# Rebalancing of the per-row finishing work in both passes: base assembly, x reload, scaling of g, and the G layout for a wider second-pass matmul

A Trainium2 kernel in raw Bass, reviewed for correctness before it was run.

## The reference

~~~python
import numpy as np
import jax
import jax.numpy as jnp
def _softmax(x, axis=-1):
    return jax.nn.softmax(x, axis=axis)
def _gelu(x):
    return jax.nn.gelu(x, approximate=True)
def _silu(x):
    return jax.nn.silu(x)
def _sigmoid(x):
    return jax.nn.sigmoid(x)
def _layernorm(x, axis=-1, eps=1e-05):
    m = jnp.mean(x, axis=axis, keepdims=True)
    v = jnp.var(x, axis=axis, keepdims=True)
    return (x - m) / jnp.sqrt(v + eps)
def _scatter_add(tgt, idx, src, axis=0):
    return tgt.at[idx].add(src)
def _segment_sum(src, seg, n):
    return jax.ops.segment_sum(src, seg, n)
kernel_name = 'mk_adj_preln_d1_adj_r2_415518'
def setup_inputs(seed: int=0):
    np.random.seed(seed)
    _w = jnp.asarray
    def _rec_inputs():
        import jax
        import jax.numpy as jnp
        _gk = jax.random.key(seed)
        x = -0.0005207 + 1.001 * jax.random.normal(jax.random.fold_in(_gk, 1), (8192, 256), jnp.float32)
        _a = jax.random.bernoulli(jax.random.fold_in(_gk, 2), 0.000976562, (8192, 8192))
        _a = jnp.logical_or(_a, jnp.eye(8192, dtype=bool))
        _af = _a.astype(jnp.float32)
        _af = _af * jax.random.uniform(jax.random.fold_in(_gk, 3), (8192, 8192), jnp.float32, 0.05, 1)
        adj = _af
        return (x, adj)
    x, adj = _rec_inputs()
    def _L0_gnn_setup():
        import jax, jax.numpy as jnp
        import numpy as np
        N = 2048
        IN_F = 256
        OUT_F = 256
        key = jax.random.key(seed)
        k1, k2, k3, k4 = jax.random.split(key, 4)
        x = jax.random.normal(k1, (N, IN_F), dtype=jnp.float32)
        adj = jax.random.uniform(k2, (N, N), dtype=jnp.float32)
        bound = 1.0 / np.sqrt(IN_F)
        W = jax.random.uniform(k3, (OUT_F, IN_F), minval=-bound, maxval=bound, dtype=jnp.float32)
        b = jax.random.uniform(k4, (OUT_F,), minval=-bound, maxval=bound, dtype=jnp.float32)
        return {'x': x, 'adj': adj, 'W': W, 'b': b}
    _L0_gnn_all = _L0_gnn_setup()
    _L0_gnn_in = {k: v for k, v in _L0_gnn_all.items() if k in ('W', 'b')}
    del _L0_gnn_all
    return {'x': x, 'adj': adj, 'L0_gnn_W': _L0_gnn_in['W'], 'L0_gnn_b': _L0_gnn_in['b']}
def reference(x, adj, L0_gnn_W, L0_gnn_b):
    import jax
    import jax.numpy as jnp
    def _L0_gnn_ref(x, adj, W, b):
        import jax, jax.numpy as jnp
        import numpy as np
        N = 2048
        IN_F = 256
        OUT_F = 256
        adj_hat = adj + jnp.eye(adj.shape[0], dtype=adj.dtype)
        d = 1.0 / jnp.sqrt(adj_hat.sum(axis=1))
        norm_adj = d[:, None] * adj_hat * d[None, :]
        h = norm_adj @ x
        return h @ W.T + b
    h = jnp.maximum(_layernorm(x, axis=-1), 0.0)
    x = x + _L0_gnn_ref(h, adj, L0_gnn_W, L0_gnn_b)
    return x
_drawn_inputs = setup_inputs
def setup_inputs(seed=0):
    import zlib
    import numpy as np
    out = dict(_drawn_inputs(seed))
    spreads = {}
    factors = {}
    for name, (base, spread) in spreads.items():
        noise = np.random.default_rng([zlib.crc32(name.encode()), seed]).standard_normal(out[name].shape)
        drawn = base * np.exp(spread * noise) if base else spread * noise
        out[name] = jnp.asarray(drawn.astype(out[name].dtype))
    for name, factor in factors.items():
        out[name] = (out[name] * factor).astype(out[name].dtype)
    return out
~~~

## The kernel before

This version passed the check below.

~~~python
from contextlib import ExitStack
import concourse.bass as bass
from concourse import mybir
P = 128
N = 8192
F = 256
R = 512
C = R // P
BLOCKS = N // R
GROUP = 4
GROUPS = BLOCKS // GROUP
BODY = 4
AHEAD = C * BODY
ROW_BODIES = BLOCKS // BODY
LN_EPS = 1e-5
GW = 2 * F + 2
SUMMED = F + 2
SUM4, MIX4, MUL4 = "NNNN", "TNTN", "TTTT"
PASS1_LOOPS = [[(SUM4, 2), (SUM4, 2)], [(MIX4, 1), (MIX4, 1), (SUM4, 2)],
               [(MIX4, 2), (MIX4, 2)], [(MIX4, 2), (MUL4, 2)]]
class Phase:
    def __init__(self, second, group, loops, bodies_before, t_before, rows_before, acc_before):
        self.second, self.group, self.loops = second, group, loops
        self.row0 = GROUP * group
        self.bodies = sum(n for _, n in loops)
        self.t_units = sum(kind.count("T") * n for kind, n in loops)
        self.n_units = sum(kind.count("N") * n for kind, n in loops)
        self.t_first = GROUP * group if second else 0
        self.n_first = GROUP * group
        self.bodies_before, self.t_before = bodies_before, t_before
        self.rows_before, self.acc_before = rows_before, acc_before
    def loop(self, k, row):
        found = []
        for j in (range(1) if k == 0 else range(1, len(self.loops))):
            before = self.loops[:j]
            found.append((*self.loops[j], self.bodies_before + self.bodies * row + sum(n for _, n in before),
                          sum(n * what.count("T") for what, n in before),
                          sum(n * what.count("N") for what, n in before)))
        return found
    def at(self, row):
        return self.row0 + row
def phases():
    found, bodies, t, rows, acc = [], 0, 0, 0, 0
    plans = [(False, g, PASS1_LOOPS[g]) for g in range(GROUPS)]
    plans += [(True, g, [(MUL4, 1), (MUL4, GROUPS - g - 1)][:GROUPS - g]) for g in range(GROUPS)]
    for second, g, loops in plans:
        ph = Phase(second, g, loops, bodies, t, rows, acc)
        found.append(ph)
        bodies += GROUP * ph.bodies
        t += GROUP * ph.t_units
        rows += GROUP
        acc += GROUP if ph.t_units else 0
    return found
def each_row(eng, plan, step):
    for ph, behind in zip(plan, [*plan[1:], None]):
        with eng.Fori(0, GROUP - 1) as row:
            step(ph, row, ph, row + 1)
        step(ph, GROUP - 1, behind, 0)
def gnn_kernel(nc, x_rows, adj_t, adj_n, w_t, bias, out_rows):
    f32, f32r = mybir.dt.float32, mybir.dt.float32r
    ALU, ACT, AX = mybir.AluOpType, mybir.ActivationFunctionType, mybir.AxisListType.X
    PHASES = phases()
    FIRST, SECOND = PHASES[:GROUPS], PHASES[GROUPS:]
    base_dram = nc.dram_tensor("base_dram", (BLOCKS, P, C, F), f32)
    ctx = ExitStack()
    with ctx:
        def sb(name, shape, dt=f32):
            return ctx.enter_context(nc.sbuf_tensor(name, shape, dt))
        def pb(name, shape):
            return ctx.enter_context(nc.psum_tensor(name, shape, f32))
        def sem(name):
            return ctx.enter_context(nc.semaphore(name))
        G = sb("G", [P, N // P, GW], f32r)
        raw = [sb(f"raw{s}", [P, C, R]) for s in range(BODY)]
        a_hi = sb("a_hi", [P, C, R], f32r)
        a_lo = sb("a_lo", [P, C, R], f32r)
        wt = sb("wt", [P, 2, F])
        bias_all = sb("bias_all", [P, F])
        ident = sb("ident", [P, P])
        zeros = sb("zeros", [P, P], f32r)
        minus_half = sb("minus_half", [P, C])
        x_in = sb("x_in", [P, C, F])
        x_bias = sb("x_bias", [P, C, F])
        h = sb("h", [P, C, F])
        h_t = sb("h_t", [P, 2, R])
        stats = sb("stats", [P, C, 6])
        meanvar = sb("meanvar", [P, C, 2])
        var_eps = sb("var_eps", [P, C])
        rstd = sb("rstd", [P, C])
        newton = sb("newton", [P, C])
        sums = sb("sums", [P, C, BLOCKS])
        total = sb("total", [P, C])
        d_row = sb("d_row", [P, C])
        d_all = sb("d_all", [P, N // P])
        part = sb("part", [P, C, SUMMED])
        g_all = sb("g_all", [P, C, F])
        base_in = x_in
        scaled = h
        result = g_all
        acc = pb("acc", [P, 2 * C, 512])
        tr_ps = acc[:, C:C + 2, :]
        g_ps = acc[:, C + 2:C + 4, :]
        raw_in = [sem(f"raw_in{s}") for s in range(BODY)]
        act_done = sem("act_done")
        dve_done = sem("dve_done")
        tile_used = sem("tile_used")
        const_in = sem("const_in")
        ident0 = sem("ident0")
        const_ready = sem("const_ready")
        x_here = sem("x_here")
        x_free = sem("x_free")
        stats_ready = sem("stats_ready")
        pool_step = sem("pool_step")
        h_ready = sem("h_ready")
        tr_ready = sem("tr_ready")
        ht_ready = sem("ht_ready")
        g_ready = sem("g_ready")
        g_used = sem("g_used")
        act_sums = sem("act_sums")
        sums_free = sem("sums_free")
        total_ready = sem("total_ready")
        d_ready = sem("d_ready")
        stats_step = sem("stats_step")
        g_added = sem("g_added")
        G_ready = sem("G_ready")
        base_ready = sem("base_ready")
        base_stored = sem("base_stored")
        base_here = sem("base_here")
        acc_free = sem("acc_free")
        scaled_ready = sem("scaled_ready")
        out_ready = sem("out_ready")
        out_stored = sem("out_stored")
        pool_gate = sem("pool_gate")
        dve_gate = sem("dve_gate")
        def gate(eng, signal):
            eng.sem_inc(signal, 1)
        block = ctx.enter_context(nc.Block())
        @block.sync
        def _(sp):
            sp.dma_start(wt[:, :, :], w_t).then_inc(const_in, 16)
            sp.dma_start(bias_all[:, :], bias[0:1, :].broadcast_to([P, F])).then_inc(const_in, 16)
            def load(ph, row, kind, body, t0, n0, i):
                t, n = t0 + i * kind.count("T"), n0 + i * kind.count("N")
                for s, what in enumerate(kind):
                    unit = BODY * body + s
                    sp.wait_ge(act_done, C * unit + C)
                    sp.wait_ge(dve_done, C * unit + C)
                    if what == "T":
                        src = adj_t[bass.ds(ph.at(row), 1), bass.ds(ph.t_first + t, 1), :, :, :]
                        t = t + 1
                    else:
                        src = adj_n[bass.ds(ph.at(row), 1), bass.ds(ph.n_first + n, 1), :, :, :]
                        n = n + 1
                    sp.dma_start(raw[s][:, :, :], src.rearrange("a b p c j -> (a b p) c j")).then_inc(raw_in[s], 16)
            for ph in PHASES:
                with sp.Fori(0, GROUP) as row:
                    if not ph.second:
                        sp.wait_ge(x_free, ph.at(row) + 1)
                        sp.dma_start(x_in[:, :, :], x_rows[bass.ds(ph.at(row), 1), :, :, :].rearrange(
                            "a p c f -> (a p) c f")).then_inc(x_here, 16)
                    for k in range(2):
                        for kind, count, body, t0, n0 in ph.loop(k, row):
                            with sp.Fori(0, count) as i:
                                load(ph, row, kind, body + i, t0, n0, i)
        @block.gpsimd
        def _(pool):
            pool.memset(ident[:, :], 0.0).then_inc(ident0, 1)
            pool.memset(minus_half[:, :], -0.5)
            pool.memset(zeros[:, :].bitcast(f32), 0.0)
            pool.memset(G[:, :, F:F + 2].bitcast(f32), 1.0)
            pool.wait_ge(ident0, 1)
            pool.affine_select(out=ident[:, :], in_=ident[:, :], compare_op=ALU.not_equal, fill=1.0, base=0,
                               pattern=[[-1, P]], channel_multiplier=1).then_inc(const_ready, 1)
            pool.wait_ge(const_ready, 1)
            pool.wait_ge(const_in, 32)
            NORM_STEPS, ROW_STEPS = 6, 10
            def rsqrt(step, out, v):
                step(pool.tensor_tensor(out, v, minus_half[:, :], ALU.pow))
                step(pool.tensor_tensor(newton[:, :], out, out, ALU.mult))
                step(pool.tensor_tensor(newton[:, :], newton[:, :], v, ALU.mult))
                step(pool.tensor_scalar(newton[:, :], newton[:, :], -0.5, 1.5, ALU.mult, ALU.add))
                return pool.tensor_tensor(out, out, newton[:, :], ALU.mult)
            bias_c = bias_all[:, :].rearrange("p (a f) -> p a f", a=1).broadcast_to([P, C, F])
            def normalise(at, step, first_one=False):
                pool.wait_ge(stats_ready, at + 1)
                gate(pool, pool_gate)
                step(pool.tensor_scalar(var_eps[:, :], meanvar[:, :, 1], LN_EPS, None, ALU.add))
                step(rsqrt(step, rstd[:, :], var_eps[:, :]))
                if not first_one:
                    pool.wait_ge(tr_ready, at)
                    gate(pool, pool_gate)
                for c in range(C):
                    last = pool.tensor_scalar(h[:, c, :], x_in[:, c, :], meanvar[:, c, 0:1], rstd[:, c:c + 1],
                                              ALU.subtract, ALU.mult)
                last.then_inc(h_ready, 1)
            def add_bias():
                pool.tensor_tensor(x_bias[:, :, :], x_in[:, :, :], bias_c, ALU.add).then_inc(x_free, 1)
            def first(ph, row, behind, row_behind):
                done = [0]
                at = ph.at(row)
                def step(ins):
                    done[0] += 1
                    ins.then_inc(pool_step, 1)
                    pool.wait_ge(pool_step, NORM_STEPS + at * ROW_STEPS + done[0])
                    gate(pool, pool_gate)
                pool.wait_ge(total_ready, at + 1)
                rsqrt(step, d_row[:, :], total[:, :]).then_inc(d_ready, 1)
                if not behind.second:
                    normalise(behind.at(row_behind), step)
                pool.wait_ge(base_ready, at + 1)
                gate(pool, pool_gate)
                pool.dma_start(base_dram[bass.ds(at, 1), :, :, :].rearrange("a p c f -> (a p) c f"),
                               x_bias[:, :, :]).then_inc(base_stored, 16)
                pool.wait_ge(base_stored, 16 * at + 16)
                if not behind.second:
                    add_bias()
                    assert done[0] == ROW_STEPS
            def second(ph, row, behind, row_behind):
                at = ph.at(row)
                pool.wait_ge(out_ready, at + 1)
                gate(pool, pool_gate)
                pool.dma_start(base_in[:, :, :], base_dram[bass.ds(at, 1), :, :, :].rearrange(
                    "a p c f -> (a p) c f")).then_inc(base_here, 16)
                pool.wait_ge(out_ready, at + 2)
                gate(pool, pool_gate)
                pool.dma_start(out_rows[bass.ds(at, 1), :, :, :].rearrange("a p c f -> (a p) c f"),
                               result[:, :, :]).then_inc(out_stored, 16)
                pool.wait_ge(out_stored, 16 * at + 16)
            at_start = [0]
            def start_step(ins):
                at_start[0] += 1
                ins.then_inc(pool_step, 1)
                pool.wait_ge(pool_step, at_start[0])
            normalise(0, start_step, True)
            add_bias()
            assert at_start[0] == NORM_STEPS
            each_row(pool, PHASES, lambda ph, *rest: (second if ph.second else first)(ph, *rest))
        @block.scalar
        def _(act):
            act.sem_inc(act_done, AHEAD)
            def units(ph, row, kind, body, t0, n0, i):
                t = ph.t_before + ph.t_units * row + t0 + i * kind.count("T")
                n = n0 + i * kind.count("N")
                for s, what in enumerate(kind):
                    act.wait_ge(raw_in[s], 16 * (body + 1))
                    if what == "T":
                        for b in range(C):
                            act.wait_ge(tile_used, C * t + b + 1)
                            nc.scalar.copy(a_hi[:, b, :], raw[s][:, b, :]).then_inc(act_done, 1)
                        t = t + 1
                    else:
                        for c in range(C // 2):
                            nc.scalar.activation(raw[s][:, c, :], raw[s][:, c, :], ACT.Copy,
                                                 accum_out=sums[:, c, bass.ds(n, 1)]).then_inc(act_done, 2)
                        n = n + 1
            def loops(ph, row, k):
                for kind, count, body, t0, n0 in ph.loop(k, row):
                    if k == 0 and not ph.second:
                        act.wait_ge(sums_free, ph.at(row) + 1)
                    with act.Fori(0, count) as i:
                        units(ph, row, kind, body + i, t0, n0, i)
            def step(ph, row, behind, row_behind):
                at = ph.at(row)
                loops(ph, row, 1)
                if not ph.second:
                    act.wait_ge(tr_ready, at + 1)
                    nc.scalar.activation(h_t[:, 0, :], tr_ps[:, 0, :], ACT.Relu)
                    nc.scalar.activation(h_t[:, 1, :], tr_ps[:, 1, :], ACT.Relu).then_inc(ht_ready, 1)
                if behind:
                    loops(behind, row_behind, 0)
                if ph.second:
                    act.wait_ge(tile_used, C * (ph.t_before + ph.t_units * (row + 1)) + C)
                    act.wait_ge(out_ready, at + 1)
                    for c in range(C):
                        nc.scalar.activation(scaled[:, c, :], acc[:, bass.ds(C * (row % 2) + c, 1), F:2 * F], ACT.Copy,
                                             scale=d_all[:, bass.ds(C * at + c, 1)]).then_inc(scaled_ready, 1)
            loops(PHASES[0], 0, 0)
            each_row(act, PHASES, step)
        @block.vector
        def _(dve):
            dve.sem_inc(dve_done, AHEAD)
            dve.sem_inc(acc_free, C)
            for buffer_free in (x_free, g_used, sums_free, out_ready):
                dve.sem_inc(buffer_free, 1)
            def units(ph, row, kind, body, t0, n0, i):
                n = n0 + i * kind.count("N")
                for s, what in enumerate(kind):
                    if what == "T":
                        for b in range(C):
                            dve.wait_ge(act_done, AHEAD + C * (BODY * body + s) + b + 1)
                            nc.vector.tensor_tensor(a_lo[:, b, :], raw[s][:, b, :], a_hi[:, b, :].bitcast(f32),
                                                    ALU.subtract).then_inc(dve_done, 1)
                    else:
                        dve.wait_ge(raw_in[s], 16 * (body + 1))
                        nc.vector.tensor_reduce(sums[:, C // 2:C, bass.ds(n, 1)], raw[s][:, C // 2:C, :], AX,
                                                ALU.add).then_inc(dve_done, C)
                        n = n + 1
            def loops(ph, row, k):
                for kind, count, body, t0, n0 in ph.loop(k, row):
                    with dve.Fori(0, count) as i:
                        units(ph, row, kind, body + i, t0, n0, i)
            def statistics(at):
                dve.wait_ge(x_here, 16 * at + 16)
                for c in range(C):
                    last = nc.vector.bn_stats(stats[:, c, :], x_in[:, c, :])
                last.then_inc(stats_step, 1)
                dve.wait_ge(stats_step, at + 1)
                gate(dve, dve_gate)
                for c in range(C):
                    last = nc.vector.bn_aggr(meanvar[:, c, :], stats[:, c, :])
                last.then_inc(stats_ready, 1)
            def row_sums(ph, row):
                row_done = AHEAD + C * BODY * (ph.bodies_before + ph.bodies * (row + 1))
                dve.wait_ge(act_done, row_done)
                dve.wait_ge(dve_done, row_done)
                nc.vector.tensor_reduce(total[:, :], sums[:, :, 0:ph.n_units], AX, ALU.add).then_inc(sums_free, 1)
                dve.wait_ge(sums_free, ph.at(row) + 2)
                if ph.t_units:
                    dve.wait_ge(tile_used, C * (ph.t_before + ph.t_units * (row + 1)) + C)
                    for c in range(C):
                        nc.vector.tensor_copy(part[:, c, :], acc[:, c, 0:SUMMED]).then_inc(acc_free, 1)
                    dve.wait_ge(acc_free, C * (ph.acc_before + row + 2))
                    nc.vector.scalar_tensor_tensor(out=total[:, :], in0=part[:, :, F], scalar=1.0, in1=total[:, :],
                                                   op0=ALU.add, op1=ALU.add).then_inc(total_ready, 1)
                else:
                    nc.vector.tensor_scalar(total[:, :], total[:, :], 1.0, None, ALU.add).then_inc(total_ready, 1)
            def finish_first(ph, row):
                at = ph.at(row)
                dve.wait_ge(d_ready, at + 1)
                nc.vector.tensor_copy(d_all[:, bass.ds(C * at, C)], d_row[:, :])
                dve.wait_ge(g_ready, at + 1)
                for c in range(C):
                    g_c = g_ps[:, c // 2, F * (c % 2):F * (c % 2) + F]
                    nc.vector.tensor_scalar(g_all[:, c, :], g_c, d_row[:, c:c + 1], None, ALU.mult)
                    last = nc.vector.tensor_scalar(G[:, bass.ds(C * at + c, 1), 0:F], g_c, d_row[:, c:c + 1], None, ALU.mult)
                last.then_inc(g_used, 1)
                dve.wait_ge(g_used, at + 2)
                nc.vector.tensor_tensor(G[:, bass.ds(C * at, C), F + 2:GW], g_all[:, :, :],
                                        G[:, bass.ds(C * at, C), 0:F].bitcast(f32), ALU.subtract).then_inc(G_ready, 1)
                if ph.t_units:
                    nc.vector.tensor_tensor(g_all[:, :, :], g_all[:, :, :], part[:, :, 0:F], ALU.add).then_inc(g_added, 1)
                    dve.wait_ge(g_added, ph.acc_before + row + 1)
                dve.wait_ge(x_free, at + 2)
                for c in range(C):
                    last = nc.vector.scalar_tensor_tensor(out=x_bias[:, c, :], in0=g_all[:, c, :],
                                                          scalar=d_row[:, c:c + 1], in1=x_bias[:, c, :],
                                                          op0=ALU.mult, op1=ALU.add)
                last.then_inc(base_ready, 1)
            def finish_second(ph, row):
                at = ph.at(row)
                dve.wait_ge(base_here, 16 * at + 16)
                for c in range(C):
                    dve.wait_ge(scaled_ready, C * at + c + 1)
                    nc.vector.scalar_tensor_tensor(out=scaled[:, c, :], in0=acc[:, bass.ds(C * (row % 2) + c, 1), 0:F],
                                                   scalar=d_all[:, bass.ds(C * at + c, 1)], in1=scaled[:, c, :],
                                                   op0=ALU.mult, op1=ALU.add).then_inc(acc_free, 1)
                dve.wait_ge(acc_free, C * (ph.acc_before + row + 2))
                nc.vector.tensor_tensor(result[:, :, :], scaled[:, :, :], base_in[:, :, :],
                                        ALU.add).then_inc(out_ready, 1)
            def step(ph, row, behind, row_behind):
                loops(ph, row, 1)
                if not ph.second:
                    row_sums(ph, row)
                    if not behind.second:
                        statistics(behind.at(row_behind))
                if behind:
                    loops(behind, row_behind, 0)
                (finish_second if ph.second else finish_first)(ph, row)
            statistics(0)
            loops(PHASES[0], 0, 0)
            each_row(dve, PHASES, step)
        @block.tensor
        def _(pe):
            pe.sem_inc(tile_used, C)
            pe.wait_ge(const_ready, 1)
            pe.wait_ge(const_in, 32)
            def mm(out, stationary, moving, start=False):
                return nc.tensor.matmul(out, stationary, moving, start=start, stop=False, skip_group_check=True)
            def open_banks(bank, freed):
                for c in range(C):
                    pe.wait_ge(acc_free, freed + c + 1)
                    mm(acc[:, bank + c, 0:2], zeros[:, :], zeros[:, 0:2], start=True)
            def products(ph, kind, bank, body, t):
                for s in [s for s, what in enumerate(kind) if what == "T"]:
                    for b in range(C):
                        Gb = G[:, bass.ds(C * (ph.t_first + t) + b, 1), :]
                        pe.wait_ge(dve_done, AHEAD + C * (BODY * body + s) + b + 1)
                        for c in range(C):
                            hi, lo = a_hi[:, b, P * c:P * c + P], a_lo[:, b, P * c:P * c + P]
                            if ph.second:
                                mm(acc[:, bank + c, 0:F], hi, Gb[:, :, 0:F])
                                mm(acc[:, bank + c, F:2 * F], hi, Gb[:, :, F + 2:GW])
                                last = mm(acc[:, bank + c, 0:F], lo, Gb[:, :, 0:F])
                            else:
                                mm(acc[:, c, 0:SUMMED], hi, Gb[:, :, 0:SUMMED])
                                mm(acc[:, c, 0:F], hi, Gb[:, :, F + 2:GW])
                                last = mm(acc[:, c, 0:SUMMED], lo, Gb[:, :, 0:SUMMED])
                        last.then_inc(tile_used, 1)
                    t = t + 1
            def loops(ph, row, k, bank):
                for kind, count, body, t0, n0 in ph.loop(k, row):
                    if "T" in kind:
                        with pe.Fori(0, count) as i:
                            products(ph, kind, bank, body + i, t0 + i * kind.count("T"))
            for ph in FIRST:
                if ph.group:
                    pe.wait_ge(G_ready, GROUP * ph.group - 1)
                with pe.Fori(0, GROUP) as row:
                    at = ph.at(row)
                    if ph.t_units:
                        open_banks(0, C * (ph.acc_before + row))
                    loops(ph, row, 0, 0)
                    pe.wait_ge(h_ready, at + 1)
                    for k in range(2):
                        for c in range(C):
                            last = nc.tensor.transpose(tr_ps[:, k, P * c:P * c + P], h[:, c, P * k:P * k + P], ident[:, :])
                    last.then_inc(tr_ready, 1)
                    if ph.group:
                        pe.wait_ge(G_ready, GROUP * ph.group)
                    loops(ph, row, 1, 0)
                    pe.wait_ge(ht_ready, at + 1)
                    pe.wait_ge(g_used, at + 1)
                    for c in range(C):
                        for k in range(2):
                            last = nc.tensor.matmul(g_ps[:, c // 2, F * (c % 2):F * (c % 2) + F],
                                                    h_t[:, k, P * c:P * c + P], wt[:, k, :],
                                                    start=(k == 0), stop=(k == 1))
                    last.then_inc(g_ready, 1)
            pe.wait_ge(acc_free, C * (SECOND[0].acc_before + 1))
            for ph in SECOND:
                with pe.Fori(0, GROUP // 2) as pair:
                    for side in range(2):
                        row = 2 * pair + side
                        open_banks(C * side, C * (ph.acc_before + row - 1))
                        loops(ph, row, 0, C * side)
                        pe.wait_ge(G_ready, BLOCKS)
                        loops(ph, row, 1, C * side)
def kernel(x, adj, L0_gnn_W, L0_gnn_b):
    import numpy as np
    import concourse.bacc as bacc
    from concourse.bass_utils import run_bass_kernel_spmd
    x, adj = np.asarray(x), np.asarray(adj)
    W, b = np.asarray(L0_gnn_W), np.asarray(L0_gnn_b)
    x_rows = np.ascontiguousarray(x.reshape(BLOCKS, C, P, F).transpose(0, 2, 1, 3))
    adj_t = np.ascontiguousarray(adj.reshape(BLOCKS, R, BLOCKS, C, P).transpose(0, 2, 4, 3, 1))
    adj_n = np.ascontiguousarray(adj.reshape(BLOCKS, C, P, BLOCKS, R).transpose(0, 3, 2, 1, 4))
    w_t = np.ascontiguousarray(W.T.reshape(2, P, F).transpose(1, 0, 2))
    bias = np.ascontiguousarray(b.reshape(1, F))
    given = {"x_rows": x_rows, "adj_t": adj_t, "adj_n": adj_n, "w_t": w_t, "bias": bias}
    nc = bacc.Bacc("TRN2", target_bir_lowering=False, num_devices=1)
    args = [nc.dram_tensor(name, a.shape, mybir.dt.from_np(a.dtype), kind="ExternalInput").ap()
            for name, a in given.items()]
    out = nc.dram_tensor("out_rows", x_rows.shape, mybir.dt.float32, kind="ExternalOutput").ap()
    gnn_kernel(nc, *args, out)
    r = run_bass_kernel_spmd(nc, [given], core_ids=[0])
    got = r.results[0]["out_rows"]
    return np.ascontiguousarray(got.transpose(0, 2, 1, 3).reshape(N, F))
~~~

## The change

The change takes work off the Vector engine. ScalarE now scales g out of PSUM, and GpSimd forms `g + part` and stores it as the base. In the second pass GpSimd reloads x, multiplies the base by d, and adds x and the bias. `x_in` is released as soon as the row is normalised. G is padded to two halves of 258 columns, so that one 512-column matmul multiplies `a_hi` with both the high and the low half of G.

~~~diff
--- before.py
+++ after.py
@@ -12,10 +12,10 @@
 BODY = 4
 AHEAD = C * BODY
 ROW_BODIES = BLOCKS // BODY
 LN_EPS = 1e-5
-GW = 2 * F + 2
 SUMMED = F + 2
+GW = 2 * SUMMED
 SUM4, MIX4, MUL4 = "NNNN", "TNTN", "TTTT"
 PASS1_LOOPS = [[(SUM4, 2), (SUM4, 2)], [(MIX4, 1), (MIX4, 1), (SUM4, 2)],
                [(MIX4, 2), (MIX4, 2)], [(MIX4, 2), (MUL4, 2)]]
 class Phase:
@@ -79,9 +79,9 @@
         ident = sb("ident", [P, P])
         zeros = sb("zeros", [P, P], f32r)
         minus_half = sb("minus_half", [P, C])
         x_in = sb("x_in", [P, C, F])
-        x_bias = sb("x_bias", [P, C, F])
+        base_out = sb("base_out", [P, C, F])
         h = sb("h", [P, C, F])
         h_t = sb("h_t", [P, 2, R])
         stats = sb("stats", [P, C, 6])
         meanvar = sb("meanvar", [P, C, 2])
@@ -94,8 +94,10 @@
         d_all = sb("d_all", [P, N // P])
         part = sb("part", [P, C, SUMMED])
         g_all = sb("g_all", [P, C, F])
         base_in = x_in
+        x_again = base_out
+        base = part[:, :, 0:F]
         scaled = h
         result = g_all
         acc = pb("acc", [P, 2 * C, 512])
         tr_ps = acc[:, C:C + 2, :]
@@ -107,9 +109,8 @@
         const_in = sem("const_in")
         ident0 = sem("ident0")
         const_ready = sem("const_ready")
         x_here = sem("x_here")
-        x_free = sem("x_free")
         stats_ready = sem("stats_ready")
         pool_step = sem("pool_step")
         h_ready = sem("h_ready")
         tr_ready = sem("tr_ready")
@@ -120,13 +121,16 @@
         sums_free = sem("sums_free")
         total_ready = sem("total_ready")
         d_ready = sem("d_ready")
         stats_step = sem("stats_step")
-        g_added = sem("g_added")
         G_ready = sem("G_ready")
         base_ready = sem("base_ready")
         base_stored = sem("base_stored")
+        base_step = sem("base_step")
+        x_here_again = sem("x_here_again")
         base_here = sem("base_here")
+        g_scaled = sem("g_scaled")
+        full_base = sem("full_base")
         acc_free = sem("acc_free")
         scaled_ready = sem("scaled_ready")
         out_ready = sem("out_ready")
         out_stored = sem("out_stored")
@@ -154,9 +158,9 @@
                     sp.dma_start(raw[s][:, :, :], src.rearrange("a b p c j -> (a b p) c j")).then_inc(raw_in[s], 16)
             for ph in PHASES:
                 with sp.Fori(0, GROUP) as row:
                     if not ph.second:
-                        sp.wait_ge(x_free, ph.at(row) + 1)
+                        sp.wait_ge(h_ready, ph.at(row) + 1)
                         sp.dma_start(x_in[:, :, :], x_rows[bass.ds(ph.at(row), 1), :, :, :].rearrange(
                             "a p c f -> (a p) c f")).then_inc(x_here, 16)
                     for k in range(2):
                         for kind, count, body, t0, n0 in ph.loop(k, row):
@@ -192,10 +196,8 @@
                 for c in range(C):
                     last = pool.tensor_scalar(h[:, c, :], x_in[:, c, :], meanvar[:, c, 0:1], rstd[:, c:c + 1],
                                               ALU.subtract, ALU.mult)
                 last.then_inc(h_ready, 1)
-            def add_bias():
-                pool.tensor_tensor(x_bias[:, :, :], x_in[:, :, :], bias_c, ALU.add).then_inc(x_free, 1)
             def first(ph, row, behind, row_behind):
                 done = [0]
                 at = ph.at(row)
                 def step(ins):
@@ -206,22 +208,39 @@
                 pool.wait_ge(total_ready, at + 1)
                 rsqrt(step, d_row[:, :], total[:, :]).then_inc(d_ready, 1)
                 if not behind.second:
                     normalise(behind.at(row_behind), step)
+                    assert done[0] == ROW_STEPS
+                pool.wait_ge(g_scaled, at + 1)
+                gate(pool, pool_gate)
+                if ph.t_units:
+                    last = pool.tensor_tensor(base_out[:, :, :], g_all[:, :, :], part[:, :, 0:F], ALU.add)
+                else:
+                    last = pool.tensor_copy(base_out[:, :, :], g_all[:, :, :])
+                last.then_inc(base_ready, 1)
                 pool.wait_ge(base_ready, at + 1)
                 gate(pool, pool_gate)
                 pool.dma_start(base_dram[bass.ds(at, 1), :, :, :].rearrange("a p c f -> (a p) c f"),
-                               x_bias[:, :, :]).then_inc(base_stored, 16)
+                               base_out[:, :, :]).then_inc(base_stored, 16)
                 pool.wait_ge(base_stored, 16 * at + 16)
-                if not behind.second:
-                    add_bias()
-                    assert done[0] == ROW_STEPS
             def second(ph, row, behind, row_behind):
                 at = ph.at(row)
-                pool.wait_ge(out_ready, at + 1)
-                gate(pool, pool_gate)
                 pool.dma_start(base_in[:, :, :], base_dram[bass.ds(at, 1), :, :, :].rearrange(
                     "a p c f -> (a p) c f")).then_inc(base_here, 16)
+                pool.dma_start(x_again[:, :, :], x_rows[bass.ds(at, 1), :, :, :].rearrange(
+                    "a p c f -> (a p) c f")).then_inc(x_here_again, 16)
+                pool.wait_ge(base_here, 16 * at + 16)
+                gate(pool, pool_gate)
+                for c in range(C):
+                    last = pool.tensor_scalar(base_in[:, c, :], base_in[:, c, :], d_all[:, bass.ds(C * at + c, 1)],
+                                              None, ALU.mult)
+                last.then_inc(base_step, 1)
+                pool.wait_ge(x_here_again, 16 * at + 16)
+                pool.tensor_tensor(x_again[:, :, :], x_again[:, :, :], bias_c, ALU.add).then_inc(base_step, 1)
+                pool.wait_ge(base_step, 2 * at + 2)
+                pool.wait_ge(out_ready, at + 1)
+                pool.tensor_tensor(base, base_in[:, :, :], x_again[:, :, :], ALU.add).then_inc(full_base, 1)
+                pool.wait_ge(full_base, at + 1)
                 pool.wait_ge(out_ready, at + 2)
                 gate(pool, pool_gate)
                 pool.dma_start(out_rows[bass.ds(at, 1), :, :, :].rearrange("a p c f -> (a p) c f"),
                                result[:, :, :]).then_inc(out_stored, 16)
@@ -231,9 +250,8 @@
                 at_start[0] += 1
                 ins.then_inc(pool_step, 1)
                 pool.wait_ge(pool_step, at_start[0])
             normalise(0, start_step, True)
-            add_bias()
             assert at_start[0] == NORM_STEPS
             each_row(pool, PHASES, lambda ph, *rest: (second if ph.second else first)(ph, *rest))
         @block.scalar
         def _(act):
@@ -267,8 +285,15 @@
                     nc.scalar.activation(h_t[:, 0, :], tr_ps[:, 0, :], ACT.Relu)
                     nc.scalar.activation(h_t[:, 1, :], tr_ps[:, 1, :], ACT.Relu).then_inc(ht_ready, 1)
                 if behind:
                     loops(behind, row_behind, 0)
+                if not ph.second:
+                    act.wait_ge(d_ready, at + 1)
+                    act.wait_ge(g_ready, at + 1)
+                    for c in range(C):
+                        last = nc.scalar.activation(g_all[:, c, :], g_ps[:, c // 2, F * (c % 2):F * (c % 2) + F], ACT.Copy,
+                                                    scale=d_row[:, c:c + 1])
+                    last.then_inc(g_scaled, 1)
                 if ph.second:
                     act.wait_ge(tile_used, C * (ph.t_before + ph.t_units * (row + 1)) + C)
                     act.wait_ge(out_ready, at + 1)
                     for c in range(C):
@@ -279,9 +304,9 @@
         @block.vector
         def _(dve):
             dve.sem_inc(dve_done, AHEAD)
             dve.sem_inc(acc_free, C)
-            for buffer_free in (x_free, g_used, sums_free, out_ready):
+            for buffer_free in (h_ready, g_used, sums_free, out_ready):
                 dve.sem_inc(buffer_free, 1)
             def units(ph, row, kind, body, t0, n0, i):
                 n = n0 + i * kind.count("N")
                 for s, what in enumerate(kind):
@@ -327,36 +352,23 @@
             def finish_first(ph, row):
                 at = ph.at(row)
                 dve.wait_ge(d_ready, at + 1)
                 nc.vector.tensor_copy(d_all[:, bass.ds(C * at, C)], d_row[:, :])
-                dve.wait_ge(g_ready, at + 1)
-                for c in range(C):
-                    g_c = g_ps[:, c // 2, F * (c % 2):F * (c % 2) + F]
-                    nc.vector.tensor_scalar(g_all[:, c, :], g_c, d_row[:, c:c + 1], None, ALU.mult)
-                    last = nc.vector.tensor_scalar(G[:, bass.ds(C * at + c, 1), 0:F], g_c, d_row[:, c:c + 1], None, ALU.mult)
-                last.then_inc(g_used, 1)
+                dve.wait_ge(g_scaled, at + 1)
+                nc.vector.tensor_copy(G[:, bass.ds(C * at, C), 0:F], g_all[:, :, :]).then_inc(g_used, 1)
                 dve.wait_ge(g_used, at + 2)
-                nc.vector.tensor_tensor(G[:, bass.ds(C * at, C), F + 2:GW], g_all[:, :, :],
+                nc.vector.tensor_tensor(G[:, bass.ds(C * at, C), SUMMED:SUMMED + F], g_all[:, :, :],
                                         G[:, bass.ds(C * at, C), 0:F].bitcast(f32), ALU.subtract).then_inc(G_ready, 1)
-                if ph.t_units:
-                    nc.vector.tensor_tensor(g_all[:, :, :], g_all[:, :, :], part[:, :, 0:F], ALU.add).then_inc(g_added, 1)
-                    dve.wait_ge(g_added, ph.acc_before + row + 1)
-                dve.wait_ge(x_free, at + 2)
-                for c in range(C):
-                    last = nc.vector.scalar_tensor_tensor(out=x_bias[:, c, :], in0=g_all[:, c, :],
-                                                          scalar=d_row[:, c:c + 1], in1=x_bias[:, c, :],
-                                                          op0=ALU.mult, op1=ALU.add)
-                last.then_inc(base_ready, 1)
             def finish_second(ph, row):
                 at = ph.at(row)
-                dve.wait_ge(base_here, 16 * at + 16)
+                dve.wait_ge(full_base, at + 1)
                 for c in range(C):
                     dve.wait_ge(scaled_ready, C * at + c + 1)
                     nc.vector.scalar_tensor_tensor(out=scaled[:, c, :], in0=acc[:, bass.ds(C * (row % 2) + c, 1), 0:F],
                                                    scalar=d_all[:, bass.ds(C * at + c, 1)], in1=scaled[:, c, :],
                                                    op0=ALU.mult, op1=ALU.add).then_inc(acc_free, 1)
                 dve.wait_ge(acc_free, C * (ph.acc_before + row + 2))
-                nc.vector.tensor_tensor(result[:, :, :], scaled[:, :, :], base_in[:, :, :],
+                nc.vector.tensor_tensor(result[:, :, :], scaled[:, :, :], base,
                                         ALU.add).then_inc(out_ready, 1)
             def step(ph, row, behind, row_behind):
                 loops(ph, row, 1)
                 if not ph.second:
@@ -383,18 +395,18 @@
             def products(ph, kind, bank, body, t):
                 for s in [s for s, what in enumerate(kind) if what == "T"]:
                     for b in range(C):
                         Gb = G[:, bass.ds(C * (ph.t_first + t) + b, 1), :]
+                        both = Gb.rearrange("p a (two w) -> p (a two) w", two=2)[:, :, 0:F]
                         pe.wait_ge(dve_done, AHEAD + C * (BODY * body + s) + b + 1)
                         for c in range(C):
                             hi, lo = a_hi[:, b, P * c:P * c + P], a_lo[:, b, P * c:P * c + P]
                             if ph.second:
-                                mm(acc[:, bank + c, 0:F], hi, Gb[:, :, 0:F])
-                                mm(acc[:, bank + c, F:2 * F], hi, Gb[:, :, F + 2:GW])
+                                mm(acc[:, bank + c, :], hi, both)
                                 last = mm(acc[:, bank + c, 0:F], lo, Gb[:, :, 0:F])
                             else:
                                 mm(acc[:, c, 0:SUMMED], hi, Gb[:, :, 0:SUMMED])
-                                mm(acc[:, c, 0:F], hi, Gb[:, :, F + 2:GW])
+                                mm(acc[:, c, 0:F], hi, Gb[:, :, SUMMED:SUMMED + F])
                                 last = mm(acc[:, c, 0:SUMMED], lo, Gb[:, :, 0:SUMMED])
                         last.then_inc(tile_used, 1)
                     t = t + 1
             def loops(ph, row, k, bank):
@@ -409,9 +421,9 @@
                     at = ph.at(row)
                     if ph.t_units:
                         open_banks(0, C * (ph.acc_before + row))
                     loops(ph, row, 0, 0)
-                    pe.wait_ge(h_ready, at + 1)
+                    pe.wait_ge(h_ready, at + 2)
                     for k in range(2):
                         for c in range(C):
                             last = nc.tensor.transpose(tr_ps[:, k, P * c:P * c + P], h[:, c, P * k:P * k + P], ident[:, :])
                     last.then_inc(tr_ready, 1)
~~~

## The check

The check is the build for the chip, then a run in the instruction-level simulator with its race detector on. The run must end, and the outputs must be finite and agree with the reference within bounds. The ways it can end:

A. it passes
B. a data race: two accesses to the same memory (SBUF, PSUM or DRAM) that nothing orders, a PSUM bank conflict among them
C. a semaphore race: a wait that different increments can meet, or an increment or clear that is not ordered with a wait and can change what the wait sees
D. deadlock or hang: instructions wait on each other for ever, whether the build finds the cycle, the simulator stops, or the run times out
E. NaN or inf turns up in an output or on the way
F. wrong values: finite, but they differ from the reference by more than the check allows
G. a read of memory that was never written or still holds another tile's data, or an access out of bounds
H. the build refuses the kernel: no space, an operand or instruction that the hardware rules do not allow, or a check of the builder such as low-precision accumulation
I. the chip stops the program with an error

## The review, before the run

**G layout and the wide matmul.** `GW = 2 * SUMMED` is 516. The high half is at 0:256, the ones at 256:258, the low half at 258:514, and 514:516 is never written. `both` takes 0:F of each 258-wide half, so it skips the ones and the unwritten pair. It streams 512 columns into one full 2 KiB bank, the limit for one matmul. The remaining build doubt is a [P, 2, 256] moving operand against a [P, 512] output; [P, 1, 256] against [P, 256] was accepted before.

**Space.** The SBUF tensors sum to about 210,700 bytes per partition, against roughly 212,992 usable. It fits.

**`x_in` and `h_ready`.** DVE seeds the semaphore with 1, so normalise(at) brings it to at+2. SP waits at+1 before loading row at, and PE waits at+2. The `bn_stats` reads come before `stats_ready`, which comes before `h_ready`. Safe.

**`g_ps` and `g_all`.** ACT reads banks 6 and 7 after `g_ready`. The chain `g_scaled`, DVE copy, `g_used` holds back PE's next write. Side 1 of the second pass opens those banks only after `G_ready` reaches 16. ACT rewrites `g_all` for row at+1 after `d_ready` at+2. Pool gives that signal after its own `base_ready` wait for row at, and after DVE's `total_ready`. Safe.

**`d_row`, `base_out`, `base_dram`.** Pool waits `g_scaled` before the next rsqrt, and waits `base_stored` before using `base_out` again. `d_all` row 15 reaches Pool through `out_ready`. Safe.

**Second pass.** `base_step` gains 2 per row and the wait is 2*at+2. The wait on `full_base` comes before the next DMAs into `base_in` and `x_again`. `out_ready >= at+1` guards the rewrite of `base`. `full_base` also follows the previous `out_stored`, which protects `result`. Safe.

**Progress.** ACT gives `g_scaled` after `loops(behind, row_behind, 0)`. Those tiles need only DVE's same loop, which precedes `finish_first`, and PE's k=0 products. PE's early `G_ready` threshold is 4g-1, so no cycle forms. `ROW_STEPS` is still 4 + 6 = 10.

**Numerics.** The result is d·(g + part) + x + bias + d·acc, the same formula as before.

**`part` in the first pass deserves the least trust.** DVE used to read it itself, in the removed `g_all + part` addition, so DVE order and `g_added` covered reuse. Now Pool reads it:
`pool.tensor_tensor(base_out[:, :, :], g_all[:, :, :], part[:, :, 0:F], ALU.add)`.
DVE rewrites it one row later in `row_sums`:
`nc.vector.tensor_copy(part[:, c, :], acc[:, c, 0:SUMMED]).then_inc(acc_free, 1)`.

Take rows 4 and 5, the first pair with `t_units`. Pool's read for row 4 follows `g_scaled >= 5`. DVE waits for the same signal, finishes G for row 4, runs row 5's loops and enters `row_sums(5)`. There it waits on `act_done`, `dve_done`, `sums_free` and `tile_used`.

None of these follows Pool's read. Row 5's k=1 products need `h_ready >= 7`, which Pool gave in normalise(5), before the read. The signals after the read are `base_ready`, `base_stored` and `pool_step`, which only Pool waits on, and `pool_gate`, which nobody waits on. The next signal that reaches another engine is `d_ready` 6. Pool gives it only after `total_ready >= 6`, which DVE raises after overwriting `part`.

So Pool's read of row at and DVE's write for row at+1 are unordered, for rows 4 to 14. In time they are probably far apart, since several adjacency tiles must load in between, so the values would likely be right. A detector that follows semaphore order should still report the pair. A DVE wait on `base_ready` before the `part` copies would close it.

The other direction is ordered: DVE's write of `part` precedes `total_ready`, which Pool waits on.

Chances: A 11%, B 76%, C 3%, D 2%, E 1%, F 1%, G 1%, H 4%, I 1%.

Forecast: B.

## The result

The version failed with a data race.

~~~text
RaceCondition: Single-core race (core 0)
WRITE(part) without proper synchronization with prior op READ(part) which is Pool instruction #104, but this WRITE is only synchronized with Pool instructions through #103.
Prior Instruction I-1604 :  PL TensorTensor out=[dt.float32@base_out_set:[[1024, 128], [1, 1024]]] in=[dt.float32@g_all_set:[[1024, 128], [1, 1024]], dt.float32@part_set:[[1032, 128], [258, 4], [1, 256]]] op=AluOpType.add  update:S[base_ready]++1
Current Instruction I-5714 : DVE TensorCopy wait:S[tile_used]>=R[DVE_tmp_5711] out=[dt.float32@part_set:[[1032, 128], [1, 258]]] in=[dt.float32@acc_set:[[4096, 128], [1, 258]]]  update:S[acc_free]++1
~~~

## The repair

A later version passed the same check. Against the failing version:

~~~diff
--- before.py
+++ after.py
@@ -230,10 +230,8 @@
                     "a p c f -> (a p) c f")).then_inc(x_here_again, 16)
                 pool.wait_ge(base_here, 16 * at + 16)
                 gate(pool, pool_gate)
-                for c in range(C):
-                    last = pool.tensor_scalar(base_in[:, c, :], base_in[:, c, :], d_all[:, bass.ds(C * at + c, 1)],
-                                              None, ALU.mult)
-                last.then_inc(base_step, 1)
+                d_wide = d_all[:, bass.ds(C * at, C)].rearrange("p (c a) -> p c a", a=1).broadcast_to([P, C, F])
+                pool.tensor_tensor(base_in[:, :, :], base_in[:, :, :], d_wide, ALU.mult).then_inc(base_step, 1)
                 pool.wait_ge(x_here_again, 16 * at + 16)
                 pool.tensor_tensor(x_again[:, :, :], x_again[:, :, :], bias_c, ALU.add).then_inc(base_step, 1)
                 pool.wait_ge(base_step, 2 * at + 2)
@@ -341,6 +339,7 @@
                 nc.vector.tensor_reduce(total[:, :], sums[:, :, 0:ph.n_units], AX, ALU.add).then_inc(sums_free, 1)
                 dve.wait_ge(sums_free, ph.at(row) + 2)
                 if ph.t_units:
+                    dve.wait_ge(base_ready, ph.at(row))
                     dve.wait_ge(tile_used, C * (ph.t_before + ph.t_units * (row + 1)) + C)
                     for c in range(C):
                         nc.vector.tensor_copy(part[:, c, :], acc[:, c, 0:SUMMED]).then_inc(acc_free, 1)
~~~

## Which parts matter

Each of these was run through the same check:

- only the part of the repair at lines 233 to 236 (from `for c in range(C):`) of the failing version: failed with a data race, as before
- only the part of the repair at lines 344 to 344 (from `dve.wait_ge(tile_used, C * (ph.t_before + ph.t_units * (row + 1)) + C)`) of the failing version: passed the check

## Why

The fault is a reader that moved to another engine without a signal back to the writer. In the earlier version DVE wrote `part` in `row_sums` and read it in `finish_first`, and `g_added` marked the read as done. The change gives the read to Pool:

`last = pool.tensor_tensor(base_out[:, :, :], g_all[:, :, :], part[:, :, 0:F], ALU.add)`

DVE still rewrites the single `part` buffer one row later:

`nc.vector.tensor_copy(part[:, c, :], acc[:, c, 0:SUMMED]).then_inc(acc_free, 1)`

Rows 0 to 3 have `t_units` equal to 0, so Pool takes the `tensor_copy` branch and `part` is unused. Row 4 is the first row that writes and reads it. Row 5 is the first that can overwrite it.

Before row 5's copies, DVE waits on `act_done`, `dve_done`, `sums_free` and `tile_used`. On Pool's side, row 4's program order is `d_ready`, then normalise(5), then the wait on `g_scaled`, then the add.

- The newest Pool signal that can reach DVE through those waits is `h_ready`. The seed gives 1 and normalise(0) to normalise(5) give 6, so it stands at 7.
- PE waits for that 7 before row 5's transposes and the products behind them. `tile_used` carries it on to DVE.
- The add comes after that point. Its own signal is `base_ready`, and only Pool waits on it.
- The next Pool signal with another reader is `d_ready` for row 5. Pool gives it after `total_ready`, which DVE raises after the overwrite.

The message says the same. The write `out=[dt.float32@part_set...` waits on `S[tile_used]` and is ordered "only ... through #103". The read is #104, a Pool add with `update:S[base_ready]++1`. That #103 is the last normalising instruction fits the code, but the numbering was not counted out, so the reported row is open.

The repair that matters is one line inside `if ph.t_units:`, placed before the copies:

`dve.wait_ge(base_ready, ph.at(row))`

At row 5 it asks for 5. `base_ready` rises by one per row, in both branches, so 5 means that rows 0 to 4 have finished their add or copy. At row 4 it asks for 4, which row 3's copy supplies. The increment sits on the reading instruction itself, so the wait orders the actual read before the overwrite. This is a cure, not a silencing of the check.

It closes no cycle. Row 4's add needs row 4's `g_scaled`, and ACT gives that without waiting for row 5's `row_sums`.

The run of parts decides the rest. The wait alone passed. The other edit, which replaces four `tensor_scalar` instructions on `base_in` by one `tensor_tensor` with the broadcast `d_wide`, failed with a data race as before when applied alone. It touches only the second pass and has nothing to do with this fault. Nothing above shows why it was made.

The evidence does not settle whether the failing version would have produced wrong numbers. The check stopped at the race.

## On a chip

Harm is possible on a chip but unlikely at ordinary timing: the Trainium skill's "Trainium Architecture — The Big Picture" says engines run independently and only semaphores order them, so a late Pool add could mix row at+1's `part` into row at's stored base and give finite wrong values. By the code, DVE must first pass row at+1's remaining tiles and their products, which leaves Pool a wide margin. No chip run is shown.

## The review in hindsight

The review was right, and named the buffer, both instructions and the missing edge.

The deciding step was to follow the removed line back: "DVE used to read it itself, in the removed `g_all + part` addition, so DVE order and `g_added` covered reuse. Now Pool reads it". It then went through each wait ahead of the overwrite and each Pool signal after the read. It found that `base_ready` goes only to Pool and that `d_ready` 6 comes after the overwrite. The value `h_ready >= 7` was counted with the seed and placed before the read, which matches the message's split between #103 and #104. The wait it proposed, on `base_ready` before the `part` copies, is the line that passed alone.

One small slip has no effect. It says DVE "finishes G for row 4, runs row 5's loops and enters `row_sums(5)`". In `step`, row 5's k=0 loops run before `finish_first` of row 4, and only the k=1 loops come between.

## What to carry to other kernels

When a read of a reused buffer moves to another engine, list every wait ahead of the next overwrite and check that one of them can only be met after the new read has completed. A signal that the reading engine gave earlier in its program does not count, and neither, by itself, does one that only the reader itself waits on. Look too at what a deleted semaphore or same-engine program order used to protect. A long gap in time is not an order: the race detector reports the pair anyway.
